# A change to a kernel

A Trainium2 kernel in Tile for eight cores. Each change is traced through the code before it is run; then its result is given, and at the end why.

## The inputs

From the reference program:

~~~python
kernel_name = 'mk_sandwich_d1_jaxref_r4_2d3a0d'
~~~

The reference program's inputs, by name, type and shape, before any split over the cores:

~~~text
L0_attn_x: bfloat16 [4, 1024, 512]
L0_attn_Wq: bfloat16 [512, 512]
L0_attn_Wv: bfloat16 [512, 512]
L0_attn_Wo: bfloat16 [512, 512]
L0_attn_Wg: bfloat16 [512, 512]
L0_attn_ln_gamma: bfloat16 [512]
L0_attn_ln_beta: bfloat16 [512]
L0_attn_beta: bfloat16 [16]
L0_ffn_gate_w: bfloat16 [512, 1536]
L0_ffn_up_w: bfloat16 [512, 1536]
L0_ffn_down_w: bfloat16 [1536, 512]
L0_ffn_gate_scale: bfloat16 [1536]
L0_ffn_up_scale: bfloat16 [1536]
L0_ffn_down_scale: bfloat16 [512]
~~~

## The kernel

This version passes the check below.

~~~python
import numpy as np
from concourse import mybir
from concourse.libnrt import (
    PhysicalAddress,
    get_dma_mask_from_physical,
    logical_to_physical_core_id,
)
P = 128
D = 512
H = 16
T = 512
NT = 4
HT = 256
EPS = 1e-5
BF = mybir.dt.bfloat16
F32 = mybir.dt.float32
I32 = mybir.dt.int32
ALU = mybir.AluOpType
ACTF = mybir.ActivationFunctionType
AX = mybir.AxisListType
GROUPS = [list(range(8))]
WN = ("Wv", "Wq", "Wg", "Wo")
def input_shard_spec():
    ab = ("core_a", "core_b")
    spec = {
        "L0_attn_x": (ab, "hbm", None),
        "L0_ffn_gate_w": (ab, "hbm"),
        "L0_ffn_up_w": (ab, "hbm"),
        "L0_ffn_down_w": (ab, "hbm"),
        "L0_ffn_down_scale": ("hbm",),
    }
    for n in WN:
        spec[f"L0_attn_{n}"] = (ab, "hbm")
    spec["L0_attn_Wo"] = (("core_a", "core_b", "hbm"), None)
    return spec
def _target(arm, rank):
    lg = arm.logical
    phys = logical_to_physical_core_id(lg - lg % 8 + rank, arm.node_id_4, trn_type="TRN2")
    pa = PhysicalAddress.from_phys(phys, node_id=arm.node_id_4)
    return pa, get_dma_mask_from_physical(arm.pa.phys, phys)
def kernel(tc, ins, outs):
    nc = tc.nc
    V, S, G, TE = nc.vector, nc.scalar, nc.gpsimd, nc.tensor
    ET = mybir.EngineType
    x = ins["L0_attn_x"]
    out = outs[0][:, :, :].flatten_outer_dims()
    cst = np.zeros((P, P + 4 + 8), mybir.dt.np(BF))
    cst[:, 0:P] = np.eye(P)
    for q in range(4):
        cst[q * 32 : (q + 1) * 32, P + q] = 1.0
    expo = (T - 1) - (np.arange(P)[:, None] + P * np.arange(NT)[None, :])
    cst.view(np.uint16)[:, P + 4 :] = np.ascontiguousarray(expo, np.float32).view(np.uint16)
    cst_d = nc.inline_tensor(cst, name="cst")
    with (
        tc.sbuf_pool(name="sb", bufs=1) as sb,
        tc.sbuf_pool(name="wk", bufs=4) as wk,
        tc.sbuf_pool(name="w2", bufs=2) as w2,
        tc.psum_pool(name="pt", bufs=2) as pt,
        tc.psum_pool(name="pv", bufs=4) as pv,
        tc.psum_pool(name="pm", bufs=2) as pm,
    ):
        with tc.manual_schedule(engines={ET.Pool, ET.DVE, ET.PE, ET.Activation, ET.SP}):
            wTs = [sb.tile([P, 8, HT], BF, name=f"wT{k}") for k in range(4)]
            s0r = sb.tile([P, 4], F32, name="s0r")
            wf = [sb.tile([P, 8, 768], BF, name=f"wf{k}") for k in range(3)]
            cols = [slice(a * HT, (a + 1) * HT) for a in range(2)]
            pieces = [(0, slice(0, D), slice(0, P)), (1, slice(0, D), slice(0, P))]
            pieces += [(2, c, slice(0, P)) for c in cols]
            pieces += [(3, c, t) for c in cols for t in (slice(0, 64), slice(64, P))]
            recv = [sb.tile([P, 8, D], BF, name=f"recv{j}") for j in range(NT)]
            G.memset(s0r[:], 0.0)
            own = [sb.tile([P, 2, D], BF, name=f"own{h}") for h in range(2)]
            wn = [sb.tile([P, HT], BF, name=f"wn{k}") for k in range(3)]
            wno = sb.tile([64, D], BF, name="wno")
            ids = sb.tile([P, P + 12], BF, name="ids")
            ident, qsel, expo = ids[:, 0:P], ids[:, P : P + 4], ids[:, P + 4 :].bitcast(F32)
            be16 = sb.tile([P, H], BF, name="be16")
            beta = ins["L0_attn_beta"]
            wsh = sb.tile([P, 3, 768], BF, name="wsh")
            ds_bc = sb.tile([P, HT], BF, name="ds_bc")
            rows = sb.tile([32, P], BF, name="rows")
            gb4 = sb.tile([4, D], BF, name="gb4")
            def load_own(h):
                nc.sync.dma_start(
                    out=own[h][:],
                    in_=x[0, h * HT : (h + 1) * HT, :].rearrange("(j p) d -> p j d", p=P),
                )
            def load_row(k, n):
                r = ins[f"L0_{n}"][:].rearrange("(j p) -> j p", p=P)
                nc.sync.dma_start(out=rows[k : k + r.shape[0], :], in_=r)
            def load_ffn(k):
                if k < 2:
                    nc.sync.dma_start(out=wsh[:, k, :], in_=ins[f"L0_ffn_{('gate', 'up')[k]}_w"][:, :])
                else:
                    nc.sync.dma_start(
                        out=wsh[:, 2, :].rearrange("p (s f) -> p s f", s=3),
                        in_=ins["L0_ffn_down_w"][:, :].rearrange("(s p) f -> p s f", p=P),
                    )
            load_own(0)
            S.preload_act_table_set("natural_log_exp_and_others")
            S.dma_start(out=be16[:], in_=beta[:].partition_broadcast(P))
            S.dma_start(out=ids[:], in_=cst_d[:, :])
            nc.sync.dma_start(out=wn[0][:], in_=ins["L0_attn_Wv"][:, :])
            load_own(1)
            for k in (1, 2):
                nc.sync.dma_start(out=wn[k][:], in_=ins[f"L0_attn_{WN[k]}"][:, :])
            load_ffn(0)
            nc.sync.dma_start(out=wno[:], in_=ins["L0_attn_Wo"][:, :])
            load_row(24, "attn_ln_gamma")
            load_row(28, "attn_ln_beta")
            load_row(0, "ffn_gate_scale")
            load_row(12, "ffn_up_scale")
            half = sb.tile([P, 4], F32, name="half")
            V.memset(half[:], 0.5)
            mhalf = sb.tile([P, 2], F32, name="mhalf")
            V.memset(mhalf[:], -0.5)
            epsn = sb.tile([P, 1], F32, name="epsn")
            V.memset(epsn[:], -EPS)
            avg = sb.tile([P, 2], BF, name="avg")
            V.memset(avg[:, 0:1], -1.0 / D)
            V.memset(avg[:, 1:2], 1.0 / D)
            warm = sb.tile([P, D], BF, name="warm")
            V.memset(warm[:], 0.0)
            pw = pm.tile([P, D], F32, name="mm")
            for _ in range(4):
                TE.matmul(pw[:], warm[:, 0:P], warm[:], start=True, stop=True)
            xn = [sb.tile([P, 2, D], BF, name=f"xn{h}") for h in range(2)]
            xnT = [sb.tile([P, 4, HT], BF, name=f"xnT{h}") for h in range(2)]
            ret = [sb.tile([P, 4, HT], F32, name=f"ret{h}") for h in range(2)]
            p_t = [sb.tile([P, 4, HT], BF, name=f"p{h}") for h in range(2)]
            p2 = [sb.tile([P, 4, HT], BF, name="pp")] * 2
            g_t = [sb.tile([P, 4, HT], BF, name=f"g{h}") for h in range(2)]
            o_t = [sb.tile([P, 4, HT], BF, name=f"o{h}") for h in range(2)]
            tmp = [sb.tile([P, 2, D], BF, name=f"tmp{h}") for h in range(2)]
            x2 = [sb.tile([P, 2, D], BF, name=f"x2{h}") for h in range(2)]
            x2n = [sb.tile([P, 2, D], BF, name=f"x2n{h}") for h in range(2)]
            x2T = [sb.tile([P, 4, HT], BF, name=f"x2T{h}") for h in range(2)]
            fu = [sb.tile([P, 12, HT], BF, name=f"fu{h}") for h in range(2)]
            stage = [sb.tile([P, D], BF, name=f"stage{j}") for j in range(NT)]
            wt1 = [sb.tile([P, HT], BF, name=f"wt1{k}") for k in range(4)]
            vec = sb.tile([P, 32], F32, name="vec")
            def small(w, name, dt=F32):
                return wk.tile([P, w], dt, name=name)
            def power(n, src, sign):
                y = wk.tile([P, 2], F32, name="ry")
                e = half if sign > 0 else mhalf
                G.tensor_tensor(y[:, 0:n], src, e[:, 0:n], ALU.pow)
                return y
            def rsqrt_eps(n, var):
                l, y = small(2, "lnv"), small(2, "rsv")
                S.activation(l[:, 0:n], var, ACTF.Ln, bias=EPS)
                S.activation(y[:, 0:n], l[:, 0:n], ACTF.Exp, scale=-0.5)
                return y
            def wtile(k, d, m):
                return wTs[k][:, 2 * m + d // 2, (d % 2) * P : (d % 2 + 1) * P]
            def wo(m):
                return wTs[3][:, :, m * 64 : (m + 1) * 64]
            with tc.collective(
                replica_groups=GROUPS,
                shared_outs=[w[:] for w in (*wTs, s0r, *wf, *recv)],
                sems=4 + 1 + 3 + len(pieces),
            ) as cc:
                sem_w, sem_s, sem_f, sem_o = cc.sems[0:4], cc.sems[4], cc.sems[5:8], cc.sems[8:]
                def gather(dst, src, sem):
                    inc = cc.remote_dma_broadcast_einops(
                        dst, src, remote_sem=sem, repeat="R p f -> S p R f"
                    )
                    cc.wait_inc(sem, inc, acquire=[dst])
                def w_transpose(k):
                    ps = pt.tile([P, 2, P], BF, name="tp")
                    for d in range(2):
                        TE.transpose(ps[:, d, :], wn[k][:, d * P : (d + 1) * P], ident)
                    S.activation(wt1[k][:], ps[:].rearrange("p a b -> p (a b)"), ACTF.Copy)
                def wo_transpose():
                    ps = pt.tile([P, 4, 64], BF, name="tp")
                    for m in range(4):
                        TE.transpose(ps[:, m, :], wno[:, m * P : (m + 1) * P], ident[0:64, 0:64])
                    S.activation(wt1[3][:], ps[:].rearrange("p m o -> p (m o)"), ACTF.Copy)
                def w_gather(k):
                    gather(wTs[k][:], wt1[k][:], sem_w[k])
                def bn(src):
                    st = small(6, "st")
                    V.bn_stats(out=st[:], in_=src)
                    return st
                def transp(ps, src, j):
                    for d in range(4):
                        TE.transpose(ps[:, d, j, :], src[:, j, d * P : (d + 1) * P], ident)
                pr = sb.tile([P, H], F32, name="pr")
                lam16 = sb.tile([P, H], F32, name="lam16")
                lnl = sb.tile([P, H], F32, name="lnl")
                lam = sb.tile([P, 4], F32, name="lam")
                wdec = sb.tile([P, NT, H], BF, name="wdec")
                mv = [wk.tile([P, 2, 2], F32, name="mv") for _ in range(2)]
                def norm(dst, src, mean, r):
                    V.tensor_scalar(dst, src, mean, r, ALU.subtract, ALU.mult)
                def aggr(h, sts):
                    for j in range(2):
                        V.bn_aggr(out=mv[h][:, j, :], in_=sts[j][:])
                    return rsqrt_eps(2, mv[h][:, :, 1])
                def norm_x(h, rs):
                    for j in range(2):
                        norm(xn[h][:, j, :], own[h][:, j, :], mv[h][:, j, 0:1], rs[:, j : j + 1])
                def x_transpose(h, a, pool=pv, name="vq"):
                    ps = pool.tile([P, 2, 2, P], BF, name=name)
                    for j in range(2):
                        for d in range(2):
                            TE.transpose(
                                ps[:, d, j, :], xn[h][:, j, (2 * a + d) * P : (2 * a + d + 1) * P], ident
                            )
                    return ps
                def x_evac(h, a, ps, on_dve=False):
                    dst, src = xnT[h][:, 2 * a : 2 * a + 2, :], ps[:].rearrange("p d j t -> p d (j t)")
                    if on_dve:
                        V.tensor_copy(dst, src)
                    else:
                        S.activation(dst, src, ACTF.Copy)
                def heat(n, w=D):
                    pw = pm.tile([P, D], F32, name="mm")
                    for _ in range(n):
                        TE.matmul(pw[:, 0:w], warm[:, 0:P], warm[:, 0:w], start=True, stop=True)
                S.activation(pr[:], be16[:], ACTF.Exp, scale=-float(np.log(2.0)))
                G.tensor_scalar(lam16[:], pr[:], -1.0, 1.0, ALU.mult, ALU.add)
                G.tensor_scalar(
                    lam16[:], lam16[:], float(np.finfo(np.float32).tiny),
                    float(np.float32(1.0 - 1e-9)), ALU.max, ALU.min,
                )
                w_transpose(0)
                S.activation(lnl[:], lam16[:], ACTF.Ln)
                w_gather(0)
                rs0 = aggr(0, [bn(own[0][:, j, :]) for j in range(2)])
                for k in (1, 2):
                    w_transpose(k)
                    w_gather(k)
                for j in range(NT):
                    S.activation(wdec[:, j, :], lnl[:], ACTF.Exp, scale=expo[:, j : j + 1])
                heat(4)
                rs1 = aggr(1, [bn(own[1][:, j, :]) for j in range(2)])
                for k in (1, 2):
                    V.tensor_copy(wsh[0:1, k, 0:1], own[0][0:1, 0, 0:1])
                    load_ffn(k)
                nc.sync.dma_start(out=ds_bc[:], in_=ins["L0_ffn_down_scale"][:].partition_broadcast(P))
                for k, n in ((0, "gamma"), (2, "beta")):
                    nc.sync.dma_start(
                        out=gb4[k : k + 2, :], in_=ins[f"L0_attn_ln_{n}"][:].partition_broadcast(2)
                    )
                norm_x(0, rs0)
                px = [x_transpose(0, a) for a in range(2)]
                norm_x(1, rs1)
                for a in range(2):
                    x_evac(0, a, px[a], on_dve=a == 1)
                psA = pv.tile([P, 4, H], F32, name="vq")
                for d in range(4):
                    for j in range(NT):
                        TE.matmul(
                            psA[:, d, :], xn[j // 2][:, j % 2, d * P : (d + 1) * P], wdec[:, j, :],
                            start=(j == 0), stop=(j == NT - 1),
                        )
                Asb = sb.tile([P, 4, H], BF, name="Asb")
                V.tensor_copy(Asb[:], psA[:])
                x_evac(1, 0, x_transpose(1, 0, pt, "tp"))
                psS = pv.tile([P, 4, 4], F32, name="vq")
                for m in range(4):
                    for d in range(4):
                        TE.matmul(
                            psS[:, m, :], wtile(0, d, m), Asb[:, d, 4 * m : 4 * m + 4],
                            start=(d == 0), stop=(d == 3),
                        )
                ssel = sb.tile([P, 4, 4], F32, name="ssel")
                s0w = sb.tile([P, 4], F32, name="s0w")
                V.tensor_tensor(
                    ssel[:], psS[:], qsel.unsqueeze(1).to_broadcast([P, 4, 4]), ALU.mult
                )
                V.tensor_reduce(out=s0w[:], in_=ssel[:], op=ALU.add, axis=AX.X)
                for arm in tc.SwitchCoreId([ET.Pool], n=256):
                    r = arm.logical % 8
                    if r % 2 == 0:
                        pa, mask = _target(arm, r + 1)
                        cc.remote_dma(
                            s0r[:], s0w[:], remote_sem=sem_s,
                            pid=pa.pnc, routing_id=pa.rid, dma_engine_mask=mask & -mask,
                        )
                    else:
                        cc.wait_inc(sem_s, 1, acquire=[s0r[:]])
                lsel = sb.tile([P, 4, 4], F32, name="lsel")
                V.tensor_tensor(
                    lsel[:], lam16[:].rearrange("p (m q) -> p m q", q=4),
                    qsel.unsqueeze(1).to_broadcast([P, 4, 4]), ALU.mult,
                )
                V.tensor_reduce(out=lam[:], in_=lsel[:], op=ALU.add, axis=AX.X)
                qA = sb.tile([P, 3, 768], BF, name="qA")
                qW = [sb.tile([P, 768], BF, name=f"qW{k}") for k in range(3)]
                U16 = mybir.dt.uint16
                def quant_step(k):
                    a, w = qA[:, k, :], wsh[:, k, :]
                    V.tensor_scalar(a.bitcast(U16), w.bitcast(U16), 0x7F80, None, ALU.bitwise_and)
                    V.tensor_scalar(a, a, 2.0**-6, 24.0, ALU.max, ALU.mult)
                def quant_add(k):
                    G.tensor_tensor(wsh[:, k, :], wsh[:, k, :], qA[:, k, :], ALU.add)
                def quant_sub(k):
                    G.tensor_tensor(qW[k][:], wsh[:, k, :], qA[:, k, :], ALU.subtract)
                    if k == 2:
                        q3 = qW[k][:].rearrange("p (s f) -> p s f", s=3)
                        G.tensor_tensor(q3, q3, ds_bc[:].unsqueeze(1).to_broadcast([P, 3, HT]), ALU.mult)
                    gather(wf[k][:], qW[k][:], sem_f[k])
                def proj(ps, k, h, m, ds=range(4)):
                    for d in ds:
                        TE.matmul(ps, wtile(k, d, m), xnT[h][:, d, :], start=(d == 0), stop=(d == 3))
                pvq = [[None] * 4 for _ in range(2)]
                def vq(h, m, pool=pv, name="vq"):
                    pvq[h][m] = pool.tile([P, 2, HT], F32, name=name)
                    proj(pvq[h][m][:, 0, :], 0, h, m)
                    proj(pvq[h][m][:, 1, :], 1, h, m)
                both = slice(0, HT)
                tiles = [slice(j * P, (j + 1) * P) for j in range(2)]
                def scan(h, m, c=both):
                    if c.start:
                        first = ret[h][:, m, c.start - 1 : c.start]
                    else:
                        first = ret[0][:, m, HT - 1 : HT] if h else s0r[:, m : m + 1]
                    n = c.stop - c.start
                    V.tensor_tensor_scan(
                        ret[h][:, m, c], lam[:, m : m + 1].to_broadcast([P, n]), pvq[h][m][:, 0, c],
                        first, ALU.mult, ALU.add,
                    )
                def pmul(h, m, c=both):
                    V.tensor_tensor(p_t[h][:, m, c], ret[h][:, m, c], pvq[h][m][:, 1, c], ALU.mult)
                def psq(h, mm, c=both):
                    S.activation(
                        p2[h][:, 2 * mm : 2 * mm + 2, c], p_t[h][:, 2 * mm : 2 * mm + 2, c], ACTF.Square
                    )
                def gproj(h, mm, pg=None, qs=range(2)):
                    if pg is None:
                        pg = pm.tile([P, 2, HT], F32, name="mm")
                    for q in qs:
                        proj(pg[:, q, :], 2, h, 2 * mm + q)
                    return pg
                def gate(h, mm, pg):
                    S.activation(g_t[h][:, 2 * mm : 2 * mm + 2, :], pg[:], ACTF.Silu)
                def pstats(h, k, pst):
                    src = (p_t if k == 0 else p2)[h]
                    for j in range(2):
                        for m in range(4):
                            TE.matmul(
                                pst[:, k, j : j + 1], src[:, m, j * P : (j + 1) * P], avg[:, k : k + 1],
                                start=(m == 0), stop=(m == 3),
                            )
                def psmall(pst, between=()):
                    nmu, mu2, vr, sv = (small(2, n) for n in ("nmu", "mu2", "vr", "sv"))
                    V.tensor_copy(nmu[:], pst[:, 0, :])
                    for _ in between:
                        pass
                    V.tensor_tensor(mu2[:], nmu[:], nmu[:], ALU.mult)
                    V.tensor_tensor(vr[:], pst[:, 1, :], mu2[:], ALU.subtract)
                    V.tensor_scalar(sv[:], vr[:], EPS, EPS, ALU.add, ALU.max)
                    return nmu, sv, power(2, sv[:], 1)
                def outproj(src, j, dst, ms=range(4)):
                    for m in ms:
                        TE.matmul(
                            dst.rearrange("p (r o) -> p r o", r=8), src[:, m, j * P : (j + 1) * P], wo(m),
                            start=(m == 0), stop=(m == 3),
                        )
                class A:
                    def __init__(self, j):
                        self.j, self.c = j, tiles[j]
                    def sums(self):
                        self.pst = pt.tile([P, 2], F32, name="tp")
                        for k, src in enumerate((p_t[0], p2[0])):
                            for m in range(4):
                                TE.matmul(
                                    self.pst[:, k : k + 1], src[:, m, self.c], avg[:, k : k + 1],
                                    start=(m == 0), stop=(m == 3),
                                )
                    def small(self):
                        nm, mu, vr, self.sv = (small(1, n) for n in ("nm", "mu", "vr", "sv1"))
                        self.hl = wk.tile([P, 3], BF, name="hl3")
                        V.tensor_copy(nm[:], self.pst[:, 0:1])
                        V.tensor_scalar(mu[:], self.pst[:, 0:1], -1.0, None, ALU.mult)
                        V.tensor_copy(self.hl[:, 0:1], self.pst[:, 0:1])
                        V.scalar_tensor_tensor(
                            vr[:], nm[:], mu[:, 0:1], self.pst[:, 1:2], ALU.mult, ALU.add
                        )
                        V.tensor_tensor(self.hl[:, 1:2], nm[:], self.hl[:, 0:1], ALU.subtract)
                        V.tensor_scalar(self.sv[:], vr[:], EPS, EPS, ALU.add, ALU.max)
                    def dev(self):
                        G.tensor_tensor(self.hl[:, 2:3], self.sv[:], half[:, 0:1], ALU.pow)
                    def rows(self):
                        psr = pt.tile([3, P], BF, name="tp")
                        TE.transpose(psr[:], self.hl[:], ident)
                        self.hlT = wk.tile([3, P], BF, name="hlT3")
                        if self.j:
                            S.activation(self.hlT[:], psr[:], ACTF.Copy)
                        else:
                            V.tensor_copy(self.hlT[:], psr[:])
                    def shift(self):
                        self.pM = pv.tile([P, 4, P], F32, name="vq")
                        for m in range(4):
                            TE.matmul(
                                self.pM[:, m, :], gb4[0:3, m * P : (m + 1) * P], self.hlT[:],
                                start=True, stop=True,
                            )
                    def affine(self, mm):
                        c = w2.tile([P, 2, P], BF, name="c3")
                        for q in range(2):
                            m = 2 * mm + q
                            V.scalar_tensor_tensor(
                                c[:, q, :], p_t[0][:, m, self.c], vec[:, 24 + m : 25 + m], self.pM[:, m, :],
                                ALU.mult, ALU.add,
                            )
                        b = slice(2 * mm, 2 * mm + 2)
                        V.tensor_tensor(o_t[0][:, b, self.c], c[:], g_t[0][:, b, self.c], ALU.mult)
                def hilo(hl, a, v):
                    hlv = hl[:].rearrange("p j (a b) -> p j a b", b=2)
                    V.tensor_copy(hlv[:, :, a, 0], v[:, 0:2])
                    V.tensor_tensor(hlv[:, :, a, 1], v[:, 0:2], hlv[:, :, a, 0], ALU.subtract)
                def hilo_rows(hl):
                    psr = pt.tile([4, 2, P], BF, name="tp")
                    for j in range(2):
                        TE.transpose(psr[:, j, :], hl[:, j, :], ident)
                    hlT = wk.tile([4, HT], BF, name="hlT")
                    V.tensor_copy(hlT[:], psr[:].rearrange("p j t -> p (j t)"))
                    return hlT
                def shift(mm, hlT):
                    pM = pm.tile([P, 2, HT], F32, name="mm")
                    for q in range(2):
                        m = 2 * mm + q
                        TE.matmul(pM[:, q, :], gb4[:, m * P : (m + 1) * P], hlT[:], start=True, stop=True)
                    return pM
                def affine(mm, pM):
                    c = w2.tile([P, 2, HT], BF, name="c1")
                    for q in range(2):
                        m = 2 * mm + q
                        V.scalar_tensor_tensor(
                            c[:, q, :], p_t[1][:, m, :], vec[:, 24 + m : 25 + m], pM[:, q, :], ALU.mult, ALU.add
                        )
                        yield
                    b = slice(2 * mm, 2 * mm + 2)
                    V.tensor_tensor(o_t[1][:, b, :], c[:], g_t[1][:, b, :], ALU.mult)
                    yield
                class Z:
                    def __init__(self, h, j, pz, sv):
                        self.h, self.j, self.pz, self.sv = h, j, pz, sv
                    def stats(self):
                        self.st = bn(self.pz[:])
                    def r1(self):
                        self.mv = small(2, "zmv")
                        V.bn_aggr(out=self.mv[:], in_=self.st[:])
                        vz = small(1, "vz")
                        V.scalar_tensor_tensor(
                            vz[:], self.sv, EPS, self.mv[:, 1:2], ALU.mult, ALU.add
                        )
                        self.rz = power(1, vz[:], -1)
                    def add(self):
                        h, j = self.h, self.j
                        sm, sq = small(1, "sm"), small(1, "sq")
                        V.scalar_tensor_tensor(
                            tmp[h][:, j, :], self.pz[:], self.rz[:, 0:1], own[h][:, j, :],
                            ALU.mult, ALU.add, accum_out=sm[:],
                        )
                        jk = w2.tile([P, D], BF, name="jk")
                        S.activation(jk[:], tmp[h][:, j, :], ACTF.Square, scale=D**-0.5, accum_out=sq[:])
                        self.sm, self.sq = sm, sq
                    def mean2(self):
                        self.m = small(1, "zm")
                        V.tensor_scalar(self.m[:], self.sm[:], 1.0 / D, None, ALU.mult)
                    def mean_sq(self):
                        self.m2 = small(1, "zm2")
                        V.scalar_tensor_tensor(
                            self.m2[:], self.m[:], self.m[:, 0:1], epsn[:], ALU.mult, ALU.add
                        )
                    def r2(self):
                        v2 = small(1, "v2")
                        V.tensor_scalar(v2[:], self.sq[:], self.m2[:, 0:1], EPS, ALU.subtract, ALU.max)
                        self.rx = power(1, v2[:], -1)
                    def norm(self):
                        h, j = self.h, self.j
                        norm(x2n[h][:, j, :], tmp[h][:, j, :], self.m[:, 0:1], self.rx[:, 0:1])
                    def resid(self):
                        h, j = self.h, self.j
                        nmc = small(1, "nmc")
                        V.scalar_tensor_tensor(
                            nmc[:], self.mv[:, 0:1], -1.0, self.rz[:, 0:1], ALU.mult, ALU.mult
                        )
                        S.activation(x2[h][:, j, :], tmp[h][:, j, :], ACTF.Identity, bias=nmc[:, 0:1])
                def finish_stats(z):
                    for f in z:
                        f.mean2()
                    for f in z:
                        f.mean_sq()
                    for f in z:
                        f.r2()
                def gate_up(h, i, pgu, c, ks=range(2)):
                    for k in ks:
                        for d in range(4):
                            TE.matmul(
                                pgu[:, k, c],
                                wf[k][:, 2 * d + i // 6, (i % 6) * P : (i % 6 + 1) * P],
                                x2T[h][:, d, c], start=(d == 0), stop=(d == 3),
                            )
                def ffn_mm(h, i):
                    pgu = pv.tile([P, 2, HT], F32, name="vq")
                    gate_up(h, i, pgu, slice(0, HT))
                    return pgu
                def ffn_mm_split(h, i, n):
                    pgu = [pv.tile([P, 2, HT], F32, name="vq") for _ in range(n)]
                    for j in range(2):
                        for k in range(n):
                            gate_up(h, i + k, pgu[k], slice(j * P, (j + 1) * P))
                    return pgu
                def ffn(h, i, pgu=None):
                    if pgu is None:
                        pgu = ffn_mm(h, i)
                    act_mul(h, i, pgu, slice(0, HT))
                def act_mul(h, i, pgu, c):
                    mul(h, i, pgu, c, act(i, pgu, c))
                def act(i, pgu, c):
                    gt = wk.tile([P, HT], BF, name="gt")
                    S.activation(gt[:, c], pgu[:, 0, c], ACTF.Silu, scale=vec[:, i : i + 1])
                    return gt
                def mul(h, i, pgu, c, gt):
                    V.scalar_tensor_tensor(
                        fu[h][:, i, c], pgu[:, 1, c], vec[:, 12 + i : 13 + i], gt[:, c], ALU.mult, ALU.mult
                    )
                def down(h, j, py=None, part=range(12)):
                    if py is None:
                        py = (pm if h else pt).tile([P, D], F32, name="mm" if h else "tp")
                    for i in part:
                        q, s = i // 3, i % 3
                        TE.matmul(
                            py[:].rearrange("p (h f) -> p h f", h=2),
                            fu[h][:, i, j * P : (j + 1) * P],
                            wf[2][:, 2 * q : 2 * q + 2, s * HT : (s + 1) * HT],
                            start=(i == 0), stop=(i == 11),
                        )
                    return py
                class Y:
                    def __init__(self, h, j, py=None):
                        self.h, self.j, self.py = h, j, py
                    def stats(self):
                        self.st = bn(self.py[:])
                    def r(self):
                        self.mv = small(2, "ymv")
                        V.bn_aggr(out=self.mv[:], in_=self.st[:])
                        v = small(1, "yv")
                        V.tensor_scalar(v[:], self.mv[:, 1:2], EPS, None, ALU.add)
                        self.ry = power(1, v[:], -1)
                    def fin(self):
                        h, j = self.h, self.j
                        jj = 2 * h + j
                        yn = w2.tile([P, D], BF, name="yn")
                        norm(yn[:], self.py[:], self.mv[:, 0:1], self.ry[:, 0:1])
                        V.tensor_tensor(stage[jj][:], yn[:], x2[h][:, j, :], ALU.add)
                        self.send([jj])
                    def last(self):
                        h, j = self.h, self.j
                        st = wk.tile([P, 3, 6], F32, name="st3")
                        pools = [(pt, "tp"), (pv, "vq"), (pv, "vq")] if j else [(pm, "mm"), (pm, "mm"), (pt, "tp")]
                        py = [pool.tile([P, w], F32, name=name) for (pool, name), w in zip(pools, (HT, P, P))]
                        for a, (half, lo) in enumerate(((0, 0), (1, 0), (1, P))):
                            w = HT if a == 0 else P
                            for i in range(12):
                                q, s = i // 3, i % 3
                                TE.matmul(
                                    py[a][:], fu[h][:, i, j * P : (j + 1) * P],
                                    wf[2][:, 2 * q + half, s * HT + lo : s * HT + lo + w],
                                    start=(i == 0), stop=(i == 11),
                                )
                            V.bn_stats(out=st[:, a, :], in_=py[a][:])
                        self.mv = small(2, "ymv")
                        V.bn_aggr(out=self.mv[:], in_=st[:])
                        if j == 0:
                            v = small(1, "yv")
                            V.tensor_scalar(v[:], self.mv[:, 1:2], EPS, None, ALU.add)
                            self.ry = power(1, v[:], -1)
                        else:
                            self.ry = rsqrt_eps(1, self.mv[:, 1:2])
                        self.py = py
                    def last_norm(self):
                        h, j, py = self.h, self.j, self.py
                        nb = small(1, "nb")
                        yn = [w2.tile([P, HT], BF, name=f"yn{a}") for a in range(2)]
                        V.scalar_tensor_tensor(
                            nb[:], self.mv[:, 0:1], -1.0, self.ry[:, 0:1], ALU.mult, ALU.mult
                        )
                        norm(yn[0][:], py[0][:], self.mv[:, 0:1], self.ry[:, 0:1])
                        for b in range(2):
                            S.activation(
                                yn[1][:, b * P : (b + 1) * P], py[1 + b][:], ACTF.Identity,
                                bias=nb[:, 0:1], scale=self.ry[:, 0:1],
                            )
                        self.yn = yn
                    def last_fin(self):
                        h, j = self.h, self.j
                        jj = 2 * h + j
                        for a in range(2):
                            V.tensor_tensor(
                                stage[jj][:, cols[a]], self.yn[a][:], x2[h][:, j, cols[a]], ALU.add
                            )
                        self.send([n for n, p in enumerate(pieces) if p[0] == jj])
                    def send(self, ns):
                        for arm in tc.SwitchCoreId([ET.Pool], n=256):
                            r = arm.logical % 8
                            pa, mask = _target(arm, 0)
                            for n in ns:
                                jj, c, t = pieces[n]
                                if r:
                                    cc.remote_dma(
                                        recv[jj][t, r, c], stage[jj][t, c], remote_sem=sem_o[n],
                                        pid=pa.pnc, routing_id=pa.rid, dma_engine_mask=mask,
                                    )
                                else:
                                    cc.wait_inc(
                                        sem_o[n], 4 * 16 + 4 * 8 - mask.bit_count(),
                                        acquire=[recv[jj][t, 1:, c]],
                                    )
                psx = [None, None]
                def x2_transpose(h, j):
                    psx = (pm if h else pt).tile([P, 4, P], BF, name="mm" if h else "tp")
                    for d in range(4):
                        TE.transpose(psx[:, d, :], x2n[h][:, j, d * P : (d + 1) * P], ident)
                    c = slice(j * P, (j + 1) * P)
                    if j == 1:
                        V.tensor_copy(x2T[h][:, :, c], psx[:])
                    else:
                        S.activation(x2T[h][:, :, c], psx[:], ACTF.Copy)
                vq(0, 0)
                psv = pt.tile([P, 32], BF, name="tp")
                TE.transpose(psv[:], rows[:], ident[0:32, 0:32])
                quant_step(0)
                S.activation(vec[:], psv[:], ACTF.Copy)
                wo_transpose()
                S.preload_act_table_set("silu_and_others")
                quant_step(1)
                w_gather(3)
                quant_add(0)
                quant_sub(0)
                quant_add(1)
                for m in range(1, 4):
                    vq(0, m)
                for m in range(4):
                    scan(0, m, tiles[0])
                    pmul(0, m, tiles[0])
                    if m % 2:
                        psq(0, m // 2, tiles[0])
                a = [A(j) for j in range(2)]
                pg = gproj(0, 0)
                gate(0, 0, pg)
                px = x_transpose(1, 1, pt, "tp")
                x_evac(1, 1, px)
                scan(0, 0, tiles[1])
                pmul(0, 0, tiles[1])
                scan(0, 1, tiles[1])
                a[0].sums()
                a[0].small()
                a[0].dev()
                quant_sub(1)
                pg = gproj(0, 1)
                pmul(0, 1, tiles[1])
                psq(0, 0, tiles[1])
                gate(0, 1, pg)
                for m in range(2, 4):
                    scan(0, m, tiles[1])
                    pmul(0, m, tiles[1])
                psq(0, 1, tiles[1])
                pg = gproj(1, 0, None, (0,))
                a[0].rows()
                gproj(1, 0, pg, (1,))
                gate(1, 0, pg)
                a[0].shift()
                a[1].sums()
                pg = gproj(1, 1)
                gate(1, 1, pg)
                a[0].affine(0)
                a[1].small()
                a[1].dev()
                a[0].affine(1)
                z = []
                pz = pm.tile([P, D], F32, name="mm")
                z.append(Z(0, 0, pz, a[0].sv[:]))
                outproj(o_t[0], 0, pz[:], ms=(0, 1))
                outproj(o_t[0], 0, pz[:], ms=(2, 3))
                vq(1, 0)
                a[1].rows()
                z[0].stats()
                a[1].shift()
                a[1].affine(0)
                z[0].r1()
                a[1].affine(1)
                z[0].add()
                pz = pm.tile([P, D], F32, name="mm")
                z.append(Z(0, 1, pz, a[1].sv[:]))
                outproj(o_t[0], 1, pz[:])
                vq(1, 1, pm, "mm")
                z[0].mean2()
                z[0].mean_sq()
                z[0].r2()
                z[1].stats()
                z[1].r1()
                z[0].norm()
                x2_transpose(0, 0)
                z[1].add()
                vq(1, 2, pm, "mm")
                scan(1, 0)
                finish_stats(z[1:])
                pmul(1, 0)
                z[1].norm()
                pgu = []
                for i in range(4):
                    pgu.append(pv.tile([P, 2, HT], F32, name="vq"))
                    gate_up(0, i, pgu[i], tiles[0])
                    act_mul(0, i, pgu[i], tiles[0])
                    if i == 2:
                        x2_transpose(0, 1)
                quant_step(2)
                quant_add(2)
                quant_sub(2)
                scan(1, 1)
                for i in range(4):
                    gate_up(0, i, pgu[i], tiles[1])
                    act_mul(0, i, pgu[i], tiles[1])
                    if i == 0:
                        pmul(1, 1)
                        psq(1, 0)
                    if i == 1:
                        scan(1, 2)
                        pmul(1, 2)
                    if i == 2:
                        vq(1, 3, pm, "mm")
                    if i == 3:
                        scan(1, 3)
                        pmul(1, 3)
                ffn(0, 4)
                psq(1, 1)
                ffn(0, 5)
                pgu = ffn_mm(0, 6)
                pst = pt.tile([P, 2, 2], F32, name="tp")
                for k in range(2):
                    pstats(1, k, pst)
                nmu, sv, dev = psmall(pst)
                hl = wk.tile([P, 2, 4], BF, name="hl")
                hilo(hl, 0, nmu)
                ffn(0, 6, pgu)
                hilo(hl, 1, dev)
                ffn(0, 7)
                pg = [ffn_mm(0, 8)]
                hlT = hilo_rows(hl)
                pg.append(pv.tile([P, 2, HT], F32, name="vq"))
                gate_up(0, 9, pg[1], slice(0, HT), ks=(0,))
                ffn(0, 8, pg[0])
                aff = [affine(mm, shift(mm, hlT)) for mm in range(2)]
                gate_up(0, 9, pg[1], slice(0, HT), ks=(1,))
                pg += [ffn_mm(0, 10), ffn_mm(0, 11)]
                for f in z:
                    f.resid()
                z = []
                for j in range(2):
                    pz = pm.tile([P, D], F32, name="mm")
                    z.append(Z(1, j, pz, sv[:, j : j + 1]))
                for mm in range(2):
                    for _ in aff[mm]:
                        pass
                    for f in z:
                        outproj(o_t[1], f.j, f.pz[:], ms=(2 * mm, 2 * mm + 1))
                for i in range(3):
                    ffn(0, 9 + i, pg[1 + i])
                for f in z:
                    f.stats()
                    f.r1()
                y0 = Y(0, 0, down(0, 0))
                for f in z:
                    f.add()
                finish_stats(z)
                py = down(0, 1, None, range(8))
                for f in z:
                    f.norm()
                x2_transpose(1, 0)
                down(0, 1, py, range(8, 10))
                x2_transpose(1, 1)
                y1 = Y(0, 1, down(0, 1, py, range(10, 12)))
                for f in z:
                    f.resid()
                y0.stats()
                y0.r()
                y0.fin()
                pgu = ffn_mm_split(1, 0, 2)
                for i in range(8):
                    ffn(1, i, pgu[i] if i < 2 else None)
                    if i == 1:
                        y1.stats()
                    if i == 2:
                        y1.r()
                    if i == 3:
                        y1.fin()
                halves = [slice(j * P, (j + 1) * P) for j in range(2)]
                pgu = [pv.tile([P, 2, HT], F32, name="vq") for _ in range(4)]
                ys = [Y(1, j) for j in range(2)]
                for k in range(4):
                    gate_up(1, 8 + k, pgu[k], halves[0])
                    act_mul(1, 8 + k, pgu[k], halves[0])
                ys[0].last()
                for k in range(4):
                    gate_up(1, 8 + k, pgu[k], halves[1])
                    gt = act(8 + k, pgu[k], halves[1])
                    if k == 2:
                        ys[0].last_norm()
                    if k == 3:
                        ys[0].last_fin()
                    mul(1, 8 + k, pgu[k], halves[1], gt)
                S.preload_act_table_set("natural_log_exp_and_others")
                ys[1].last()
                ys[1].last_norm()
                ys[1].last_fin()
        ov = out.rearrange("(r j p) d -> j p r d", r=8, p=P)
        for arm in tc.SwitchCoreId([mybir.EngineType.SP], n=256):
            if arm.logical % 8 == 0:
                done = set()
                for j, c, t in pieces:
                    if j not in done:
                        done.add(j)
                        nc.sync.dma_start(out=ov[j][:, 0, :], in_=stage[j][:])
                    nc.sync.dma_start(out=ov[j][t, 1:, c], in_=recv[j][t, 1:, c])
~~~

## The check

Each version is built for the chip and then run in the instruction-level simulator with its race detector on. The run must end, and the outputs must be finite and agree with the reference within bounds. A version can fail by a data race, a semaphore race, a deadlock, NaN or inf, wrong values, a read of memory that it has not written, or a refusal by the build. The simulator fills memory that was never written with NaN and refuses most reads of bytes that still belong to an earlier tile. Tile gives a tile its slot at its first write; tiles of one tag take their slots in the order in which the code first writes them, while other ready work may be reordered; a deadlock over slots is found when the kernel is built.

## Change 1, to the kernel above

~~~diff
--- before.py
+++ after.py
@@ -79,6 +79,7 @@
             wsh = sb.tile([P, 3, 768], BF, name="wsh")
             ds_bc = sb.tile([P, HT], BF, name="ds_bc")
             rows = sb.tile([32, P], BF, name="rows")
+            dgam = sb.tile([P, 4, P], BF, name="dgam")
             gb4 = sb.tile([4, D], BF, name="gb4")
             def load_own(h):
                 nc.sync.dma_start(
@@ -391,23 +392,21 @@
                             S.activation(self.hlT[:], psr[:], ACTF.Copy)
                         else:
                             V.tensor_copy(self.hlT[:], psr[:])
-                    def shift(self):
+                    def gam(self):
                         self.pM = pv.tile([P, 4, P], F32, name="vq")
                         for m in range(4):
                             TE.matmul(
+                                self.pM[:, m, :], dgam[:, m, :], p_t[0][:, m, self.c], start=(m == 0), stop=False
+                            )
+                    def shift(self):
+                        for m in range(4):
+                            TE.matmul(
                                 self.pM[:, m, :], gb4[0:3, m * P : (m + 1) * P], self.hlT[:],
-                                start=True, stop=True,
+                                start=False, stop=True,
                             )
                     def affine(self, mm):
-                        c = w2.tile([P, 2, P], BF, name="c3")
-                        for q in range(2):
-                            m = 2 * mm + q
-                            V.scalar_tensor_tensor(
-                                c[:, q, :], p_t[0][:, m, self.c], vec[:, 24 + m : 25 + m], self.pM[:, m, :],
-                                ALU.mult, ALU.add,
-                            )
                         b = slice(2 * mm, 2 * mm + 2)
-                        V.tensor_tensor(o_t[0][:, b, self.c], c[:], g_t[0][:, b, self.c], ALU.mult)
+                        V.tensor_tensor(o_t[0][:, b, self.c], self.pM[:, b, :], g_t[0][:, b, self.c], ALU.mult)
                 def hilo(hl, a, v):
                     hlv = hl[:].rearrange("p j (a b) -> p j a b", b=2)
                     V.tensor_copy(hlv[:, :, a, 0], v[:, 0:2])
@@ -459,6 +458,35 @@
                         jk = w2.tile([P, D], BF, name="jk")
                         S.activation(jk[:], tmp[h][:, j, :], ACTF.Square, scale=D**-0.5, accum_out=sq[:])
                         self.sm, self.sq = sm, sq
+                    def prep(self):
+                        own_mv = mv[self.h][:, self.j, :]
+                        self.mo, vo = own_mv[:, 0:1], own_mv[:, 1:2]
+                        self.mo2, self.ve = small(1, "mo2"), small(1, "ve")
+                        V.tensor_scalar(self.mo2[:], self.mo, 2.0, None, ALU.mult)
+                        V.tensor_scalar(self.ve[:], vo, EPS, None, ALU.add)
+                    def cross(self):
+                        sx, self.nc = small(1, "sx"), small(1, "nc")
+                        jk = w2.tile([P, D], BF, name="jk")
+                        V.scalar_tensor_tensor(
+                            jk[:], self.pz[:], 2.0 / D, own[self.h][:, self.j, :],
+                            ALU.mult, ALU.mult, accum_out=sx[:],
+                        )
+                        V.scalar_tensor_tensor(
+                            self.nc[:], self.mv[:, 0:1], self.mo2[:, 0:1], sx[:], ALU.mult, ALU.subtract
+                        )
+                    def comb(self):
+                        u, v = small(1, "u"), small(1, "v")
+                        self.rx, self.m = small(1, "rx"), small(1, "zm")
+                        rz = self.rz[:, 0:1]
+                        V.scalar_tensor_tensor(u[:], self.mv[:, 1:2], rz, self.nc[:], ALU.mult, ALU.subtract)
+                        V.scalar_tensor_tensor(v[:], u[:], rz, self.ve[:], ALU.mult, ALU.add)
+                        G.tensor_scalar(self.rx[:], v[:], EPS, -0.5, ALU.max, ALU.pow)
+                        V.scalar_tensor_tensor(self.m[:], self.mv[:, 0:1], rz, self.mo, ALU.mult, ALU.add)
+                    def add_only(self):
+                        h, j = self.h, self.j
+                        V.scalar_tensor_tensor(
+                            tmp[h][:, j, :], self.pz[:], self.rz[:, 0:1], own[h][:, j, :], ALU.mult, ALU.add
+                        )
                     def mean2(self):
                         self.m = small(1, "zm")
                         V.tensor_scalar(self.m[:], self.sm[:], 1.0 / D, None, ALU.mult)
@@ -634,6 +662,8 @@
                 quant_add(0)
                 quant_sub(0)
                 quant_add(1)
+                for m in range(4):
+                    S.activation(dgam[:, m, :], ident, ACTF.Copy, scale=vec[:, 24 + m : 25 + m])
                 for m in range(1, 4):
                     vq(0, m)
                 for m in range(4):
@@ -642,81 +672,88 @@
                     if m % 2:
                         psq(0, m // 2, tiles[0])
                 a = [A(j) for j in range(2)]
+                z = [Z(0, j, None, None) for j in range(2)]
                 pg = gproj(0, 0)
                 gate(0, 0, pg)
                 px = x_transpose(1, 1, pt, "tp")
-                x_evac(1, 1, px)
                 scan(0, 0, tiles[1])
                 pmul(0, 0, tiles[1])
                 scan(0, 1, tiles[1])
+                pg = gproj(0, 1, None, (0,))
                 a[0].sums()
                 a[0].small()
                 a[0].dev()
                 quant_sub(1)
-                pg = gproj(0, 1)
+                x_evac(1, 1, px)
+                gproj(0, 1, pg, (1,))
                 pmul(0, 1, tiles[1])
                 psq(0, 0, tiles[1])
                 gate(0, 1, pg)
-                for m in range(2, 4):
-                    scan(0, m, tiles[1])
-                    pmul(0, m, tiles[1])
-                psq(0, 1, tiles[1])
+                scan(0, 2, tiles[1])
+                pmul(0, 2, tiles[1])
+                a[0].gam()
                 pg = gproj(1, 0, None, (0,))
                 a[0].rows()
                 gproj(1, 0, pg, (1,))
+                scan(0, 3, tiles[1])
+                pmul(0, 3, tiles[1])
+                psq(0, 1, tiles[1])
                 gate(1, 0, pg)
                 a[0].shift()
+                a[0].affine(0)
+                a[0].affine(1)
+                pg = gproj(1, 1, None, (0,))
                 a[1].sums()
-                pg = gproj(1, 1)
-                gate(1, 1, pg)
-                a[0].affine(0)
                 a[1].small()
                 a[1].dev()
-                a[0].affine(1)
-                z = []
-                pz = pm.tile([P, D], F32, name="mm")
-                z.append(Z(0, 0, pz, a[0].sv[:]))
-                outproj(o_t[0], 0, pz[:], ms=(0, 1))
-                outproj(o_t[0], 0, pz[:], ms=(2, 3))
+                for j in range(2):
+                    z[j].sv = a[j].sv[:] if j == 0 else None
+                z[0].pz = pm.tile([P, D], F32, name="mm")
+                outproj(o_t[0], 0, z[0].pz[:])
+                gproj(1, 1, pg, (1,))
+                gate(1, 1, pg)
+                a[1].gam()
+                a[1].rows()
+                z[0].prep()
+                z[0].stats()
+                z[0].r1()
+                z[0].cross()
                 vq(1, 0)
-                a[1].rows()
-                z[0].stats()
                 a[1].shift()
+                z[0].comb()
                 a[1].affine(0)
-                z[0].r1()
                 a[1].affine(1)
-                z[0].add()
-                pz = pm.tile([P, D], F32, name="mm")
-                z.append(Z(0, 1, pz, a[1].sv[:]))
-                outproj(o_t[0], 1, pz[:])
+                z[0].add_only()
+                z[0].norm()
+                z[1].sv = a[1].sv[:]
+                z[1].pz = pv.tile([P, D], F32, name="vq")
+                outproj(o_t[0], 1, z[1].pz[:])
                 vq(1, 1, pm, "mm")
-                z[0].mean2()
-                z[0].mean_sq()
-                z[0].r2()
+                z[1].prep()
                 z[1].stats()
                 z[1].r1()
-                z[0].norm()
                 x2_transpose(0, 0)
-                z[1].add()
+                z[1].cross()
+                z[1].comb()
                 vq(1, 2, pm, "mm")
                 scan(1, 0)
-                finish_stats(z[1:])
+                z[1].add_only()
+                z[1].norm()
                 pmul(1, 0)
-                z[1].norm()
-                pgu = []
-                for i in range(4):
-                    pgu.append(pv.tile([P, 2, HT], F32, name="vq"))
-                    gate_up(0, i, pgu[i], tiles[0])
-                    act_mul(0, i, pgu[i], tiles[0])
-                    if i == 2:
+                def ffn_tile(i, j):
+                    pgu = pv.tile([P, 2, HT], F32, name="vq")
+                    gate_up(0, i, pgu, tiles[j])
+                    act_mul(0, i, pgu, tiles[j])
+                for i in range(6):
+                    ffn_tile(i, 0)
+                    if i == 4:
                         x2_transpose(0, 1)
                 quant_step(2)
                 quant_add(2)
                 quant_sub(2)
                 scan(1, 1)
-                for i in range(4):
-                    gate_up(0, i, pgu[i], tiles[1])
-                    act_mul(0, i, pgu[i], tiles[1])
+                for i in range(6):
+                    ffn_tile(i, 1)
                     if i == 0:
                         pmul(1, 1)
                         psq(1, 0)
@@ -725,12 +762,10 @@
                         pmul(1, 2)
                     if i == 2:
                         vq(1, 3, pm, "mm")
-                    if i == 3:
+                    if i == 4:
                         scan(1, 3)
                         pmul(1, 3)
-                ffn(0, 4)
-                psq(1, 1)
-                ffn(0, 5)
+                        psq(1, 1)
                 pgu = ffn_mm(0, 6)
                 pst = pt.tile([P, 2, 2], F32, name="tp")
                 for k in range(2):
~~~

### Trace

1. Hunks in order.
   - New SBUF tile `dgam` [P,4,P] BF.
   - `A.shift` splits. `gam` opens `pM` (tag `vq`) with `start=(m == 0), stop=False`, and `shift` adds with `start=False`. `affine` becomes one multiply from PSUM, and tag `c3` goes.
   - `Z` gains `prep`, `cross`, `comb` and `add_only`, with `wk` tags mo2, ve, sx, nc, u, v, rx.
   - `dgam` is filled by four Copy activations.
   - The half-0 schedule is reordered, `z[1].pz` moves to tag `vq`, and the ffn loop runs i = 0..5 per tile with a fresh `pgu` per (i, j).
   - `psq(1, 1)` moves into that loop, and `ffn(0, 4)` and `ffn(0, 5)` go.

2. `dgam` contents. `S.activation(dgam[:, m, :], ident, ACTF.Copy, scale=vec[:, 24 + m : 25 + m])` follows `S.activation(vec[:], psv[:], ACTF.Copy)` in program order, and Tile adds the dependency. `load_row(24, "attn_ln_gamma")` fills rows 24..27, so `vec[:, 24+m]` is gamma for block m. Row k of `dgam[:, m, :]` is gamma_k at column k, a diagonal. Gamma came through a BF tile, so its BF copy is exact. Copy with a per-partition scale is the ordinary `func(scale*in+bias)` form, and the Trainium skill's ScalarE page says cheap functions such as copy sit in every set, so no table is missing. All four blocks are written before the first `gam`.

3. Does `start=False` on m = 1..3 add to stale PSUM? `pM` is 4*128*4 = 2048 B, exactly one bank. The m=0 matmul has `start=True`. The Trainium skill's PSUM page says that this clears the written bits of the whole 2 KiB bank over the quadrants written, here all four. It then sets bits for columns 0..127. m=1 finds columns 128..255 clear and overwrites them, and m=2 and m=3 do the same for theirs. No second clear follows, so after `gam` all 512 columns hold gamma*p with bits set. By the written bits, `shift` with `start=False` adds to each. PE writes land in issue order, and between `gam` and `shift` PE works only on other tiles (other banks). On the written bits, this closes.

4. Value of `affine`. `gb4[0:3]` holds gamma, gamma, beta against hi(-mean), lo(-mean), dev. The sum is gamma*p - gamma*mean + beta*dev, which equals the old `c`. The shapes `pM[:, b, :]` and `g_t[0][:, b, self.c]` are both [P,2,P]. There is one PSUM input, and the output is SBUF. Legal and equal.

5. Are the operands of `gam` ready? `a[0].gam()` reads `p_t[0]` tile 0 for m 0..3, which the first scan loop wrote. `a[1].gam()` reads tile 1, whose last writer `pmul(0, 3, tiles[1])` is earlier. `a[1].sums()` also needs `psq(0, 1, tiles[1])`, which is earlier too. `x_evac(1, 1, px)` still precedes `gproj(1, 0, None, (0,))`, the first reader of that part of `xnT[1]`.

6. Tag `vq`, four slots. pvq00..03 fill s0..s3.
   - `a[0].gam()` takes s0: `pmul(0, 0, tiles[1])` is earlier.
   - `a[1].gam()` takes s1: `pmul(0, 1, tiles[1])` is earlier.
   - `vq(1, 0)` takes s2 after `pmul(0, 2, tiles[1])`.
   - `z[1].pz` takes s3 after `pmul(0, 3, tiles[1])`.
   - `ffn_tile(0,0)` takes s0 (pM0 read by `affine`); `ffn_tile(1,0)` takes s1.
   - `ffn_tile(2,0)` takes s3: `z[1].cross()` and `z[1].add_only()` precede it.
   - `ffn_tile(3,0)` takes s2: `scan(1, 0)` and `pmul(1, 0)` precede the loop.
   - From there each tile is drained by its own `act_mul` before the slot returns, through `ffn_tile(5,1)`.
   Every release precedes its taker in program order, so no cycle forms.

7. Tag `mm`, two slots A, B. g00 A, g01 B, g10 A after gate(0,0), g11 B after `gate(0, 1, pg)`, `z[0].pz` A after `gate(1, 0, pg)`, `vq(1,1)` B after `gate(1, 1, pg)`, `vq(1,2)` A after `z[0].add_only()`, `vq(1,3)` B at i=2 after `pmul(1, 1)` at i=0. Later `shift(0)` takes A after `pmul(1, 2)` at i=1, and `shift(1)` takes B after `pmul(1, 3)` at i=4. All backward.

8. Tag `tp`, two slots. px, then `a[0].sums`; `a[0].rows` follows `x_evac`; `a[1].sums` follows `a[0].small`; `a[1].rows` follows the copy of hlT; `x2_transpose(0, 0)` follows `a[1].small`; `x2_transpose(0, 1)` follows the evacuation in `a[1].rows`. All backward.

9. New statistics. `mv[0][:, j, :]` is mean and variance of `own[0][:, j, :]` from `aggr`; no later code rewrites it, and tag `mv` has four slots for two tiles. `sx` = (2/D)*sum(z*x). `nc` = 2*mz*mo - sx = -2cov. `u` = varz*rz + 2cov. `v` = varz*rz^2 + 2cov*rz + varx + EPS. That is the variance of `tmp` plus EPS. `m` = mz*rz + mo is its mean. `rx` = max(v,EPS)^-0.5, matching the old `r2`.

10. Does `accum_out` with `ALU.mult, ALU.mult` sum or multiply? The old `add` used mult, add and took a sum. The per-set accumulator rule for this form is not on the printed lines and the Trainium skill does not say which op it folds with. A sum is what the formula relies on; this stays a residual risk.

11. Presence of attributes. `z` is created with `pz` and `sv` None. `z[0].sv` and `z[0].pz` are set before `z[0].stats()`, `z[1].sv` before `z[1].r1()`. `norm` reads `self.m` and `self.rx`, both from `comb`. `resid` reads `mv`, `rz` and `tmp`, all present. `self.nc` does not shadow the outer `nc`. Inside methods, `small` and `norm` resolve to the kernel functions, not to class attributes.

12. Engines. `cross` reads one PSUM and one SBUF tensor on VectorE. `G.tensor_scalar(..., ALU.max, ALU.pow)` touches SBUF only; pow already runs on that engine through `power`. Tag `jk` has two slots, and its users are serial on their tiles.

13. Ffn cover. Tile 0 and tile 1 write `fu[0]` for i 0..5; `ffn` handles 6..11. `x2_transpose(0, 1)` at i=4 follows `z[1].norm()` and precedes every tile-1 read. `psq(1, 1)` at i=4 follows `pmul(1, 2)` and `pmul(1, 3)`, and precedes `pstats`. No gap.

14. Space. `dgam` adds 1024 B, removal of `c3` frees 2*512 B, and seven tags of four 32 B slots add 896 B: small growth.

15. Weighing. No certain fault emerged. The riskiest new access is the accumulation in `pM`, whose written bits are settled by `start=(m == 0)` over a one-bank tile. The fold of `accum_out` is the remaining doubt, ahead of builder acceptance of the new operand forms. The forecast is a pass.

Verdict before the run: it passes the check (chance of passing: 82 in 100).

### Result

The version was refused by the build.

~~~text
AssertionError: tensor_scalar on nc.gpsimd: op0=max and op1=pow must each be one of bypass, add, subtract, mult, max, min, is_equal, is_gt, is_ge, is_le, is_lt, the Pool engine's TENSOR_SCALAR op set (neuron-cc: NCC_IXCG966 "Instruction engine check failed (Pool)"; a bit-vector op pair is a Vector-engine-only form there, NCC_IBIR766). not_equal and the bit-vector ops run on nc.vector.tensor_scalar; divide, pow, mod and abs_max on neither engine's tensor_scalar
~~~

## Why change 1 failed

Another version passed the same check. Against the failing version:

~~~diff
--- before.py
+++ after.py
@@ -402,7 +402,7 @@
                         for m in range(4):
                             TE.matmul(
                                 self.pM[:, m, :], gb4[0:3, m * P : (m + 1) * P], self.hlT[:],
-                                start=False, stop=True,
+                                start=False, stop=(m == 3),
                             )
                     def affine(self, mm):
                         b = slice(2 * mm, 2 * mm + 2)
@@ -476,11 +476,12 @@
                         )
                     def comb(self):
                         u, v = small(1, "u"), small(1, "v")
-                        self.rx, self.m = small(1, "rx"), small(1, "zm")
+                        self.m = small(1, "zm")
                         rz = self.rz[:, 0:1]
                         V.scalar_tensor_tensor(u[:], self.mv[:, 1:2], rz, self.nc[:], ALU.mult, ALU.subtract)
                         V.scalar_tensor_tensor(v[:], u[:], rz, self.ve[:], ALU.mult, ALU.add)
-                        G.tensor_scalar(self.rx[:], v[:], EPS, -0.5, ALU.max, ALU.pow)
+                        V.tensor_scalar(v[:], v[:], EPS, None, ALU.max)
+                        self.rx = power(1, v[:], -1)
                         V.scalar_tensor_tensor(self.m[:], self.mv[:, 0:1], rz, self.mo, ALU.mult, ALU.add)
                     def add_only(self):
                         h, j = self.h, self.j
@@ -706,8 +707,7 @@
                 a[1].sums()
                 a[1].small()
                 a[1].dev()
-                for j in range(2):
-                    z[j].sv = a[j].sv[:] if j == 0 else None
+                z[0].sv = a[0].sv[:]
                 z[0].pz = pm.tile([P, D], F32, name="mm")
                 outproj(o_t[0], 0, z[0].pz[:])
                 gproj(1, 1, pg, (1,))
~~~

The build stops in `Z.comb`, at `G.tensor_scalar(self.rx[:], v[:], EPS, -0.5, ALU.max, ALU.pow)`. `G` is `nc.gpsimd`, and the message gives the rule: on that engine each op of `tensor_scalar` must be one of bypass, add, subtract, mult, max, min or an ordered or equal compare. `ALU.max` is in the set and `ALU.pow` is not, so the pair is refused when the instruction is made. The message adds that pow runs on neither engine's `tensor_scalar`, so naming `V` instead would not have helped. It prints the pair max and pow on gpsimd, and only the line in `comb` has it.

The passing kernel takes pow in another form: `power` issues `G.tensor_tensor(y[:, 0:n], src, e[:, 0:n], ALU.pow)` with the exponent in `half` or `mhalf`. That is why its pows build.

The repair puts the floor on `V.tensor_scalar(v[:], v[:], EPS, None, ALU.max)` and the root on `self.rx = power(1, v[:], -1)`, whose exponent is -0.5. The value is the same, so the fault is cured, not hidden. The `small(1, "rx")` allocation goes because `power` returns its own tile.

On a chip. The build refuses this version, so no program exists and nothing reaches a chip.

The trace in hindsight. Step 12 went wrong. It quotes `G.tensor_scalar(..., ALU.max, ALU.pow)` and closes it with "pow already runs on that engine through `power`". That assumed the op set belongs to the engine, whatever the instruction. The printed `power` is a `G.tensor_tensor`, with the exponent spread into `half` and `mhalf` tiles, and every printed `G.tensor_scalar` of the passing kernel uses only mult, add, max and min. That difference was visible before the run; the exact op set comes from the message.

Step 9 checked the value of `rx` and not its form. Step 10's doubt over `accum_out` with mult and mult concerns `cross`, which no hunk of the repair alters, and the passing version went through the check with it. Step 7 lists `vq(1,1)` and later takers of `mm` correctly. Step 15 carried the error of step 12 on: it put builder acceptance of the new operand forms behind the `accum_out` doubt, and builder acceptance is where the version failed.

To carry over. When a change folds a pow into a gpsimd `tensor_scalar`, check the op against that instruction's own set: pow accepted in `tensor_tensor` on the same engine does not show that `tensor_scalar` takes it.
